# A change to a kernel

A Trainium2 kernel in raw Bass for eight cores. Each change is traced through the code before it is run; then its result is given, and at the end why.

## The inputs

From the reference program:

~~~python
kernel_name = 'mk_flamingo_gated_d1_seqx_r4_1bb2ea'
~~~

The reference program's inputs, by name, type and shape, before any split over the cores:

~~~text
x: float32 [4, 512, 256]
ctx_1024: float32 [4, 1601, 256]
g_xattn: float32 [1]
g_ffn: float32 [1]
L0_xattn_wq: float32 [256, 256]
L0_xattn_bq: float32 [256]
L0_xattn_wk: float32 [256, 256]
L0_xattn_bk: float32 [256]
L0_xattn_wv: float32 [256, 256]
L0_xattn_bv: float32 [256]
L0_xattn_wo: float32 [256, 256]
L0_xattn_bo: float32 [256]
L0_ffn_Wr: float32 [256, 8]
L0_ffn_br: float32 [8]
L0_ffn_W1: float32 [8, 256, 1024]
L0_ffn_b1: float32 [8, 1024]
L0_ffn_W2: float32 [8, 1024, 256]
L0_ffn_b2: float32 [8, 256]
~~~

## The kernel

This version passes the check below. Parts that the changes do not touch are left out, as marked.

~~~python
import concourse.bass as bass
from concourse import mybir
from contextlib import ExitStack
fp32 = mybir.dt.float32
f32r = mybir.dt.float32r
bf16 = mybir.dt.bfloat16
ALU = mybir.AluOpType
ACT = mybir.ActivationFunctionType
AX = mybir.AxisListType
NCORES = 8
H = 16
def flamingo_rows(nc, x, ctxT, wq, wk, wv, wo, cols, rows, ident_in, Wr, W1, W2, b2, out):
    S, D = x.shape
    T = ctxT.shape[1]
    E, F = W1.shape[0], W1.shape[2]
    DK = D // H
    KT = D // 128
    ST = S // 128
    FT = F // 128
    EPS = 1e-5
    THRESH = 1e-9
    TW = T + T % 2
    NCH = 4
    CHUNK = [0] + [TW - (NCH - 1 - c) * (TW // NCH // 2 * 2) for c in range(NCH)]
    CW = max(CHUNK[c + 1] - CHUNK[c] for c in range(NCH))
    HALF_AT = CHUNK[NCH // 2]
    TP = 128
    TN = -(-T // TP)
    KPARTS = (0, 0, 1)
    QPARTS = (0, 1, 0)
    NB = len(KPARTS)
    SLOTS = 4
    HR_ = DK * SLOTS
    MAX_HI, MAX_LO = NB, SLOTS + NB
    HG = 2
    NG = H // HG
    GP = 128 // (HG * DK)
    STRIP = 32
    VC = DK + 1
    PAR = 128 // (HG * STRIP)
    STEPS = -(-TN // PAR)
    PR = 4
    BK, BQ, BV, B1 = 0, KT, 2 * KT, 3 * KT
    NCOLS = 3 * KT + E * FT
    BO, BR, GX, GF = 0, D, D + E, D + E + 1
    NROWS = D + E + 2
    def tile_rows(n):
        return min(TP, T - n * TP)
    def step_tiles(step):
        return range(PAR * step, min(PAR * step + PAR, TN))
    def chunk(c):
        return slice(CHUNK[c], CHUNK[c + 1])
    def width(c):
        return CHUNK[c + 1] - CHUNK[c]
    def real_width(c):
        return min(CHUNK[c + 1], T) - CHUNK[c]
    with ExitStack() as es:
        def buf(stack, name, shape, dt=fp32):
            return stack.enter_context(nc.sbuf_tensor(name, shape, dt))
        sems = {}
        def S_(name):
            if name not in sems:
                sems[name] = es.enter_context(nc.semaphore(name))
            return sems[name]
        psum = es.enter_context(nc.psum_tensor("psum", [128, 8 * 512], fp32))
# ... lines 66 to 70 left out
        ident_r = buf(es, "ident_r", [128, 128], f32r)
# ... lines 72 to 124 left out
        NKEEP = 1
        HR = 4
        att = ExitStack()
        k_st = buf(att, "k_st", [128, NG, TW], f32r)
        q_st = buf(att, "q_st", [128, NG, S], f32r)
# ... lines 130 to 137 left out
        HEAD = [("k", 0, 0), ("k", 1, 0), ("x",), ("v", 0), ("q",), ("k", 0, 1), ("k", 0, 2), ("k", 0, 3), ("v", 1),
                ("k", 1, 1)]
        REST = [("k", 1, 2), ("v", 2), ("k", 1, 3), ("v", 3), ("v", 4), ("v", 5), ("v", 6)]
        JOBS = HEAD + REST
        NJ = len(JOBS)
        RING = 4
        job_at = {job: i for i, job in enumerate(JOBS)}
        LOWS = [job for job in JOBS if job[0] != "v"]
        low_at = {job: i for i, job in enumerate(LOWS)}
        def wait_low(eng, job):
            eng.wait_ge(S_("low_made"), low_at[job] + 1)
        def stack_k(eng, g, first, end, done):
            m, hp = divmod(g, GP)
            eng.wait_ge(S_("rows_set"), g + 2)
            for j in range(NB):
                eng.dma_start(k_st[j:128:SLOTS, g, CHUNK[first]:CHUNK[end]].bitcast(fp32),
                              kp[KPARTS[j]][hp:128:GP, m, CHUNK[first]:CHUNK[end]].bitcast(fp32))\
                   .then_inc(S_(done), 16)
        def stack_q(eng, m):
            eng.wait_ge(S_("rows_set"), 1)
            for j in range(NB):
                eng.dma_start(q_st[j:128:SLOTS, GP * m:GP * m + GP, :].bitcast(fp32),
                              qp[QPARTS[j]][:, m, :].bitcast(fp32))\
                   .then_inc(S_(f"q_in{m}"), 16)
        def wait_k(eng, g, c):
            eng.wait_ge(S_("k_in_first" if g == 0 and c < NCH // 2 else f"k_in{g}"), 16 * NB)
        def wait_q(eng, m):
            eng.wait_ge(S_(f"q_in{m}"), 16 * NB)
        def ring_bank(job):
            return bank[4 + job_at[job] % RING]
        UNITS = ST * NCH
        LEAD, TURN_AFTER = 4, 2
        def units(g, first, end):
            order = [(st, c) for c in range(NCH) for st in range(ST)]
            return [("unit", g, *u, i) for i, u in enumerate(order)][first:end] if g < NG else []
        def with_turn(g, more):
            return more + units(g + 1, 0, TURN_AFTER) + [("turn", g)] + units(g + 1, TURN_AFTER, LEAD)
        PRO = with_turn(0, units(0, 0, UNITS))
        PRO_STEPS, todo = [], list(REST)
        for i, item in enumerate(PRO):
            PRO_STEPS.append(("item", item))
            if (i % 2 == 1 or item == ("turn", 0)) and todo:
                PRO_STEPS.append(("job", todo.pop(0)))
        assert not todo
        LOW_LAG = 2
        PRO_READS, waiting = [], []
        for at, (kind, what) in enumerate(PRO_STEPS):
            if kind == "job" and what in low_at:
                waiting.append((at + LOW_LAG, what))
            if kind == "item":
                PRO_READS.append(what)
            while waiting and waiting[0][0] <= at:
                PRO_READS.append(("low", waiting.pop(0)[1]))
        assert not waiting
        ITEM_PLAN = ((1, 1), (0, 1), (0, 0), (1, 0), (1, 1), (1, 0), (1, 1))
        NORM_AT, TURNED_AT = 2, 5
        GK = NG // KT
        def group_items(g):
            queue = with_turn(g + 1, units(g + 1, LEAD, UNITS)) if g + 1 < NG else []
            steps = []
            for first, second in ITEM_PLAN:
                steps.append((queue[:first], queue[first:first + second]))
                queue = queue[first + second:]
            assert not queue
            if g:
                steps[NORM_AT][0].insert(0, ("output", g - 1))
                if g % GK == 0:
                    steps[TURNED_AT][1].append(("attn", g // GK - 1))
            return steps
        ITEMS = [group_items(g) for g in range(NG)]
        THROUGH = PRO + [item for steps in ITEMS for first, second in steps for item in first + second] \
            + [("output", NG - 1), ("attn", KT - 1)]
        pos_of = {item: i for i, item in enumerate(THROUGH)}
        LAST_OUTPUT = pos_of["output", NG - 1]
        def slot_of(item):
            return slot[0] if pos_of[item] >= LAST_OUTPUT else slot[pos_of[item] % 2]
        def score_bank(gs, h):
            return bank[4 + (HG * gs + h) % 3]
        def slot_needs(item):
            p = pos_of[item]
            return p if p >= LAST_OUTPUT else p - 1
        def ctx_lo(eng, c):
            eng.wait_ge(S_("c_hi"), c + 1)
            eng.tensor_tensor(cT_lo[:, :, chunk(c)], ctx_raw[:, :, chunk(c)], cT_hi[:, :, chunk(c)].bitcast(fp32),
                              ALU.subtract).then_inc(S_("c_lo_side" if c in C_SIDE else "c_lo"), 1)
        C_SIDE = (1, 2)
        def wait_ctx(eng, c):
            side = sum(b <= c for b in C_SIDE)
            if side:
                eng.wait_ge(S_("c_lo_side"), side)
            eng.wait_ge(S_("c_lo"), c + 1 - side)
        SPLIT_STEPS = 2
        def split_maxima(eng):
            return [
                lambda: eng.tensor_copy(mpad[:, :, :, MAX_HI], mx[:, :, :]),
                lambda: eng.tensor_tensor(mpad[:, :, :, MAX_LO], mx[:, :, :], mpad[:, :, :, MAX_HI].bitcast(fp32),
                                          ALU.subtract)]
        LAG_V = 1
        PV_AFTER = [[gs - LAG_V] if gs >= LAG_V else [] for gs in range(NG * STEPS)]
        PIECES = 8
        LO_PIECES = 4
        W_FIRST = 2
        LO_FIRST = NG - LO_PIECES
        NH = E * FT
        LAG = 3
        WARM_START, WARM_TURN, WARM_NORM, WARM_SPLIT = 80, 7, 32, 4
        ROUTE_AT = 4
        GATE_STEPS = 22
        ROOT_STEP = 11
        GATES_AT = 19
        ADD_AT = {max(GATES_AT + 5 + e, 0 if e < NKEEP else (e + 1) * FT + LAG + 1): e for e in range(E - 1)}
        def expert_out(e, i):
            return bank[(3, 1)[i]][:, 0:D] if e == E - 1 else bank[2 + e % 2][:, D * i:D * i + D]
        def hi_piece(e, q):
            dst = (w1 if q < PIECES // 2 else w2)[e % 2][0]
            src = (w1_raw if q < PIECES // 2 else w2_raw)[e % 2]
            n = KT * F // (PIECES // 2)
            o = q % (PIECES // 2) * n
            return [t.rearrange("p a b -> p (a b)")[:, o:o + n] for t in (dst, src)]
        def lo_part(e, q):
            dst, raw = hi_piece(e, q)
            n = KT * F // (PIECES // 2)
            o = q % (PIECES // 2) * n
            lo = (w1 if q < PIECES // 2 else w2)[e % 2][1].rearrange("p a b -> p (a b)")[:, o:o + n]
            return lo, raw, dst
        def wait_lo(eng, e, second):
            if e == 0:
                eng.wait_ge(S_("we_lo_first"), LO_PIECES if second else LO_PIECES // 2)
            else:
                eng.wait_ge(S_("we_lo"), (e - 1) * PIECES + (PIECES if second else PIECES // 2))
        def lo_piece(e, q):
            i = 0 if q < LO_PIECES // 2 else 1
            n = KT * F // (LO_PIECES // 2)
            o = q % (LO_PIECES // 2) * n
            return [t.rearrange("p a b -> p (a b)")[:, o:o + n]
                    for t in ((w1, w2)[i][e % 2][1], (w1_raw, w2_raw)[i][e % 2], (w1, w2)[i][e % 2][0])]
        with nc.Block() as block:
            @block.sync
            def _(eng):
                def load_chunk(c):
                    end = min(CHUNK[c + 1], T)
                    eng.dma_start(ctx_raw[:, :, CHUNK[c]:end],
                                  ctxT[:, CHUNK[c]:end].rearrange("(k p) t -> p k t", p=128))\
                       .then_inc(S_(f"ctx_in{c}"), 16)
                def load_w(n, w):
                    eng.dma_start(w_raw[n][:, :, :], w.rearrange("(k p) n -> p k n", p=128))\
                       .then_inc(S_(f"w{n}_in"), 16)
                def load_expert(e):
                    if e >= 2:
                        wait_lo(eng, e - 2, False)
                    eng.dma_start(w1_raw[e % 2][:, :, :], W1[e, :, :].rearrange("(k p) f -> p k f", p=128))\
                       .then_inc(S_(f"w1_in{e % 2}"), 16)
                    if e >= 2:
                        wait_lo(eng, e - 2, True)
                    eng.dma_start(w2_raw[e % 2][:, :, :], W2[e, :, :].rearrange("(f p) d -> p f d", p=128))\
                       .then_inc(S_(f"w2_in{e % 2}"), 16)
# ... lines 294 to 333 left out
            def _(eng):
# ... lines 335 to 344 left out
                def set_rows(g):
                    eng.memset(k_st[:, g, :].bitcast(fp32), -1.0).then_inc(S_("rows_set"), 1)
                eng.memset(q_st[:, :, :].bitcast(fp32), 0.0).then_inc(S_("rows_set"), 1)
                for g in range(2):
                    set_rows(g)
                eng.wait_ge(S_("half_made"), 1)
                def inverse_deviation(n):
                    eng.wait_ge(S_("var_made"), n + 1)
                    eng.tensor_tensor(rstd[:, :], vpe[:, :], neg_half[:, :], ALU.pow).then_inc(S_("rstd_made"), 1)
                def weight_lo(n):
                    eng.wait_ge(S_(f"w{n}_hi"), 1)
                    eng.tensor_tensor(w_lo[n][:, :, :], w_raw[n][:, :, :], w_hi[n][:, :, :].bitcast(fp32),
                                      ALU.subtract).then_inc(S_(f"w{n}_split"), 1)
# ... lines 358 to 360 left out
                eng.wait_ge(S_("ident_in"), 16)
                eng.tensor_copy(ident_r[:, :], ident[:, :]).then_inc(S_("ident_made"), 1)
                eng.tensor_tensor(fold[:, :], ident[:, 0:HG * STRIP], ident[:, HG * STRIP:128], ALU.add)\
                   .then_inc(S_("ident_made"), 1)
# ... lines 365 to 367 left out
                def expert_lo(e, q):
                    dst, raw, hi = lo_piece(e, q)
                    eng.wait_ge(S_("we_hi"), e * PIECES + (q + 1) * PIECES // LO_PIECES)
                    eng.tensor_tensor(dst, raw, hi.bitcast(fp32), ALU.subtract).then_inc(S_("we_lo_first"), 1)
# ... lines 372 to 383 left out
            def _(eng):
                def weight_hi(n):
                    eng.wait_ge(S_(f"w{n}_in"), 16)
                    eng.activation(w_hi[n][:, :, :], w_raw[n][:, :, :], ACT.Copy).then_inc(S_(f"w{n}_hi"), 1)
                def ctx_hi(c):
                    eng.wait_ge(S_(f"ctx_in{c}"), 16)
                    if c == NCH - 1:
                        eng.wait_ge(S_("pad_made"), 1)
                    eng.activation(cT_hi[:, :, chunk(c)], ctx_raw[:, :, chunk(c)], ACT.Copy).then_inc(S_("c_hi"), 1)
                def evacuate(job):
                    at = job_at[job]
                    src = ring_bank(job)
                    eng.wait_ge(S_("proj_made"), at + 1)
                    if job[0] == "x":
                        eng.activation(xT_hi[:, :, :].rearrange("p k s -> p (k s)"), src, ACT.Copy)\
                           .then_inc(S_("proj_read"), 1)
                    elif job[0] == "v":
                        tiles = range(2 * job[1], min(2 * job[1] + 2, TN))
                        r = tile_rows(tiles[-1])
                        eng.wait_ge(S_("v_init"), 1)
                        eng.activation(
                            v_sb[0:r, tiles[0]:tiles[-1] + 1, :, 0:DK].rearrange("p n h c -> p (n h) c"),
                            src[0:r, 0:D * len(tiles)].rearrange("p (n c) -> p n c", c=DK), ACT.Copy)\
                           .then_inc(S_("proj_read"), 1)
                    else:
                        if job[0] == "k":
                            _, m, c = job
                            places = [(0, width(c), kp[0][:, m, chunk(c)], BK + m)]
                        else:
                            places = [(S * m, S, qp[0][:, m, :], BQ + m) for m in range(KT)]
                        for o, w, dst, b in places:
                            last = eng.activation(dst, src[:, o:o + w], ACT.Identity, bias=cols_c[:, b:b + 1])
                        last.then_inc(S_("proj_read"), 1)
                ctx_hi(0)
                weight_hi("k")
                weight_hi("q")
                eng.wait_ge(S_("cols_in"), 16)
                evacuate(("k", 0, 0))
                weight_hi("v")
                evacuate(("k", 1, 0))
                ctx_hi(1)
                evacuate(("x",))
                ctx_hi(2)
                evacuate(("v", 0))
                ctx_hi(3)
                evacuate(("q",))
                for job in JOBS[job_at["k", 0, 1]:]:
                    evacuate(job)
                    if job == ("v", 2):
                        weight_hi("o")
                        eng.wait_ge(S_("late_in"), 48)
                        eng.activation(tg[:, :], rows_b[:, GX:GX + 2], ACT.Tanh).then_inc(S_("tanh_made"), 1)
                        eng.activation(wr_hi[:, :, :], wr_raw[:, :, :], ACT.Copy).then_inc(S_("wr_hi"), 1)
                def expert_hi(e, q):
                    dst, raw = hi_piece(e, q)
                    eng.wait_ge(S_(f"w{1 if q < PIECES // 2 else 2}_in{e % 2}"), (e // 2 + 1) * 16)
                    if e >= 2:
                        eng.wait_ge(S_("h_made" if q < PIECES // 2 else "y_made"), (e - 1) * FT)
                    eng.activation(dst, raw, ACT.Copy).then_inc(S_("we_hi"), 1)
                def copy_output(g):
                    eng.wait_ge(S_("pv_step"), (g + 1) * STEPS)
                    if g:
                        eng.wait_ge(S_("slot_made"), pos_of["output", g - 1] + 1)
                    eng.activation(o_sb[:, :], pv_acc[:, 0:S], ACT.Copy).then_inc(S_("o_copied"), 1)
                def attn_hi(k):
                    eng.wait_ge(S_("slot_made"), pos_of["attn", k] + 1)
                    eng.activation(aT_hi[:, k, :], slot_of(("attn", k))[:, 0:S], ACT.Identity,
                                   bias=cols_c[:, BV + k:BV + k + 1]).then_inc(S_("attn_hi"), 1)
                piece = 0
                for g in range(NG):
                    for step in range(STEPS):
                        gs = g * STEPS + step
                        eng.wait_ge(S_("scores_made"), gs + 1)
                        tiles = step_tiles(step)
                        r = tile_rows(tiles[0])
                        for h in range(HG):
                            eng.activation(prob[gs % PR][0:r, 0:len(tiles), h, :],
                                           score_bank(gs, h)[0:r, 0:S * len(tiles)]
                                           .rearrange("p (n s) -> p n s", s=S), ACT.Exp, scale=float(DK) ** -0.5)\
                               .then_inc(S_("exp_made"), 1)
                        for item in ITEMS[g][step][1]:
                            if item[0] == "attn":
                                attn_hi(item[1])
                        if g and step == LAG_V - 1:
                            copy_output(g - 1)
                        if g >= W_FIRST and step % 2 == 0 and piece < PIECES:
                            expert_hi(0, piece)
                            piece += 1
                copy_output(NG - 1)
                attn_hi(KT - 1)
                for k in range(KT):
                    eng.wait_ge(S_("y_turned"), k + 1)
                    eng.activation(xT_hi[:, k, :], bank[k][:, 0:S], ACT.Copy).then_inc(S_("y_hi"), 1)
                def keep(e):
                    eng.wait_ge(S_("y_made"), (e + 1) * FT)
                    eng.activation(y_keep[e][:, :, :].rearrange("p i d -> p (i d)"), bank[2 + e % 2], ACT.Copy)\
                       .then_inc(S_("y_kept"), 1)
                for j in range(NH):
# ... lines 482 to 492 left out
                    if e + 1 < E:
                        expert_hi(e + 1, f)
                    if f == LAG + 1 and 1 <= e <= NKEEP:
                        keep(e - 1)
            @block.vector
            def _(eng):
                def row_stats(n):
                    for i in range(ST):
                        last = eng.bn_stats(stats[:, i, :], x_sb[:, i, :])
                    last.then_inc(S_("bn_made"), 1)
                    eng.wait_ge(S_("bn_made"), n + 1)
                    for i in range(ST):
                        last = eng.bn_aggr(mv[:, i, :], stats[:, i, :])
                    last.then_inc(S_("stats_made"), 1)
                    eng.wait_ge(S_("stats_made"), n + 1)
                    eng.tensor_scalar(vpe[:, :], mv[:, :, 1], EPS, None, ALU.add).then_inc(S_("var_made"), 1)
                def normalise(n):
                    eng.wait_ge(S_("rstd_made"), n + 1)
                    for i in range(ST):
                        eng.tensor_scalar(xn[:, i, :], x_sb[:, i, :], mv[:, i, 0:1], rstd[:, i:i + 1],
                                          ALU.subtract, ALU.mult).then_inc(S_("xn_made"), 1)
                def low_part(job):
                    src = ring_bank(job)
                    eng.wait_ge(S_("proj_read"), job_at[job] + 1)
                    if job[0] == "x":
                        last = eng.tensor_tensor(xT_lo[:, :, :].rearrange("p k s -> p (k s)"), src,
                                                 xT_hi[:, :, :].rearrange("p k s -> p (k s)").bitcast(fp32),
                                                 ALU.subtract)
                    else:
# ... lines 522 to 526 left out
                        for o, w, dst, hi, b in places:
                            last = eng.scalar_tensor_tensor(dst, src[:, o:o + w], cols_c[:, b:b + 1],
                                                            hi.bitcast(fp32), ALU.add, ALU.subtract)
                    last.then_inc(S_("low_made"), 1)
                eng.memset(warm_bf[:, :], 0.0).then_inc(S_("warm_set"), 1)
# ... lines 532 to 542 left out
                eng.tensor_tensor(w_lo["v"][:, :, :], w_raw["v"][:, :, :], w_hi["v"][:, :, :].bitcast(fp32),
                                  ALU.subtract).then_inc(S_("wv_split"), 1)
                low_part(("k", 0, 0))
                low_part(("k", 1, 0))
                low_part(("x",))
                ctx_lo(eng, 3)
                for job in LOWS[low_at["q",]:]:
                    if job in HEAD:
                        low_part(job)
                def prepare_routes():
                    eng.wait_ge(S_("tanh_made"), 1)
                    eng.wait_ge(S_("wr_hi"), 1)
                    eng.tensor_tensor(wr_lo[:, :, :], wr_raw[:, :, :], wr_hi[:, :, :].bitcast(fp32), ALU.subtract)\
                       .then_inc(S_("wr_split"), 1)
                    eng.tensor_scalar(br_half[:, :], rows_b[:, BR:BR + E], 0.5, None, ALU.mult)\
                       .then_inc(S_("br_halved"), 1)
                def maximum(g, st, c, u):
                    item = ("unit", g, st, c, u)
                    eng.wait_ge(S_("slot_made"), pos_of[item] + 1)
                    if u == 0 and g >= 2:
                        eng.wait_ge(S_("mx_made"), g - 1)
                    eng.tensor_reduce(mx2[:, g % 2, st, :, c],
                                      slot_of(item).rearrange("p (h t) -> p h t", h=HG)[:, :, 0:real_width(c)],
                                      AX.X, ALU.max).then_inc(S_("slot_read"), 1)
                    if u == UNITS - 1:
                        eng.wait_ge(S_("slot_read"), pos_of[item] + 1)
                        if g > 1:
                            eng.wait_ge(S_("late_m_step"), (g - 1) * SPLIT_STEPS)
                        eng.tensor_reduce(mx[:, :, :], mx2[:, g % 2, :, :, :], AX.X, ALU.max).then_inc(S_("mx_made"), 1)
                    if g == 0 and u == UNITS - 1:
                        eng.wait_ge(S_("mx_made"), 1)
                        eng.wait_ge(S_("mpad_zero"), 1)
                        for i, step in enumerate(split_maxima(eng)):
                            step().then_inc(S_("m_step"), 1)
                            if i + 1 < SPLIT_STEPS:
                                eng.wait_ge(S_("m_step"), i + 1)
                def maxima_in(g):
                    item = ("turn", g)
                    eng.wait_ge(S_("slot_made"), pos_of[item] + 1)
                    eng.tensor_tensor(q_st[:, g, :], slot_of(item)[:, 0:S], q_st[:, g, :].bitcast(fp32), ALU.add)\
                       .then_inc(S_("slot_read"), 1)
                    if g == 0:
                        prepare_routes()
                def divide(g):
                    item = ("output", g)
                    eng.wait_ge(S_("slot_made"), pos_of[item] + 1)
                    turned = slot_of(item)[:, 0:ST * HG * STRIP].rearrange("p (i h c) -> p i h c", i=ST, h=HG)
                    eng.reciprocal(rec[:, :, :], turned[:, :, :, DK]).then_inc(S_("rec_made"), 1)
                    eng.wait_ge(S_("rec_made"), g + 1)
                    eng.tensor_tensor(
                        a_st[:, :, g * HG * DK:(g + 1) * HG * DK].rearrange("p i (h c) -> p i h c", h=HG),
                        turned[:, :, :, 0:DK],
                        rec[:, :, :].rearrange("p i (h a) -> p i h a", a=1).broadcast_to([128, ST, HG, DK]),
                        ALU.mult).then_inc(S_("slot_read"), 1)
                def attn_lo(k):
                    item = ("attn", k)
                    eng.wait_ge(S_("attn_hi"), k + 1)
                    eng.scalar_tensor_tensor(aT_lo[:, k, :], slot_of(item)[:, 0:S], cols_c[:, BV + k:BV + k + 1],
                                             aT_hi[:, k, :].bitcast(fp32), ALU.add, ALU.subtract)\
                       .then_inc(S_("slot_read"), 1)
                READ = dict(unit=maximum, turn=maxima_in, low=low_part, output=divide, attn=attn_lo)
                for kind, *more in PRO_READS + THROUGH[len(PRO):]:
                    if (kind, *more) == ("output", NG - 1):
                        eng.scalar_tensor_tensor(
                            xn[:, :, :], rows_b[:, BO:BO + D].rearrange("p (a d) -> p a d", a=1)
                            .broadcast_to([128, ST, D]), tg[:, 0:1], x_sb[:, :, :], ALU.mult, ALU.add)\
                           .then_inc(S_("residual_made"), 1)
                    READ[kind](*more)
                eng.wait_ge(S_("o_projected"), 1)
                eng.wait_ge(S_("residual_made"), 1)
                eng.scalar_tensor_tensor(x_sb[:, :, :].rearrange("p i d -> p (i d)"), bank[2], tg[:, 0:1],
                                         xn[:, :, :].rearrange("p i d -> p (i d)"), ALU.mult, ALU.add)\
                   .then_inc(S_("x2_made"), 1)
                eng.wait_ge(S_("x2_made"), 1)
                row_stats(1)
                normalise(1)
                for k in range(KT):
                    eng.wait_ge(S_("y_hi"), k + 1)
                    eng.tensor_tensor(xT_lo[:, k, :], bank[k][:, 0:S], xT_hi[:, k, :].bitcast(fp32), ALU.subtract)\
                       .then_inc(S_("y_lo"), 1)
                def expert_lo(e, q):
                    dst, raw, hi = lo_part(e, q)
                    eng.wait_ge(S_("we_hi"), e * PIECES + q + 1)
                    eng.tensor_tensor(dst, raw, hi.bitcast(fp32), ALU.subtract).then_inc(S_("we_lo"), 1)
                def hidden_parts(j):
# ... lines 628 to 636 left out
                    if j % 2:
                        eng.wait_ge(S_("h_hi_odd"), j // 2 + 1)
                    else:
                        eng.wait_ge(S_("h_hi_even"), j // 2 + 1)
                        eng.wait_ge(S_("relu_made"), j + 1)
# ... lines 642 to 645 left out
                def gate_steps():
# ... lines 647 to 650 left out
                    eng.scalar_tensor_tensor(xs[:, :, :], bank[1][:, 0:ST * E].rearrange("p (i e) -> p i e", i=ST), 0.5,
                                             br_half[:, :].rearrange("p (a e) -> p a e", a=1)
                                             .broadcast_to([128, ST, E]), ALU.mult, ALU.add).then_inc(step, 1)
                    yield
                    eng.wait_ge(step, 1)
                    for i in range(ST):
                        eng.max(ranked[:, i, :], xs[:, i, :]).then_inc(step, 1)
                    yield
                    eng.wait_ge(step, 3)
# ... lines 660 to 667 left out
                    eng.tensor_tensor_scan(sums[:, :, :, :].rearrange("p a i e -> p (a i e)"),
                                           carry[:, :, :, :].rearrange("p a i e -> p (a i e)"),
                                           powers[:, :, :, :].rearrange("p a i e -> p (a i e)"), 0.0,
                                           ALU.mult, ALU.add).then_inc(step, 1)
                    yield
                    eng.wait_ge(step, 6)
# ... lines 674 to 682 left out
                    eng.wait_ge(step, 9)
                    eng.tensor_scalar(zz[:, :, :], zz[:, :, :], 1.0, 0.0, ALU.add, ALU.max).then_inc(step, 1)
                    yield
                    eng.wait_ge(step, 10)
# ... lines 687 to 696 left out
                    eng.wait_ge(step, 13)
                    eng.tensor_reduce(tau[:, :, :], tau_k[:, :, :], AX.X, ALU.max).then_inc(step, 1)
                    yield
                    eng.wait_ge(step, 14)
                    eng.tensor_tensor(tau[:, :, :], tau[:, :, :], ranked[:, :, 0:1], ALU.add).then_inc(step, 1)
                    yield
                    eng.wait_ge(step, 15)
# ... lines 704 to 710 left out
                    eng.wait_ge(step, 17)
                    eng.tensor_reduce(total[:, :, :], z2[:, :, :], AX.X, ALU.add).then_inc(step, 1)
                    yield
                    eng.wait_ge(step, 18)
# ... lines 715 to 724 left out
                    eng.wait_ge(step, 21)
                    eng.tensor_scalar(gate[:, :, :], gate[:, :, :], tg[:, 1:2], None, ALU.mult).then_inc(step, 1)
                    yield
                gates_in_steps = gate_steps()
                def gates_on(j):
                    if j >= ROUTE_AT:
                        next(gates_in_steps, None)
                def copy_gates():
                    eng.wait_ge(S_("gates_turned"), 1)
                    eng.tensor_copy(gT[:, :], bank[1][0:E, 0:S]).then_inc(S_("gT_made"), 1)
                def bias_rows():
                    eng.wait_ge(S_("bias_made"), 1)
                    eng.tensor_tensor(x_sb[:, :, :].rearrange("p i d -> p (i d)"),
                                      x_sb[:, :, :].rearrange("p i d -> p (i d)"), bank[0], ALU.add)\
                       .then_inc(S_("x_added"), ST)
                def add_expert(e, i, src):
                    eng.wait_ge(S_("x_added"), ST * e + i + 1)
                    op = eng.scalar_tensor_tensor(x_sb[:, i, :], src, gate[:, i, e:e + 1], x_sb[:, i, :],
                                                  ALU.mult, ALU.add)
                    op.then_inc(S_("x_added"), 1)
                def add_kept(e):
                    eng.wait_ge(S_("y_kept"), e + 1)
                    for i in range(ST):
                        add_expert(e, i, y_keep[e][:, i, :])
                def add_rows(e):
                    eng.wait_ge(S_("y_made"), (e + 1) * FT)
                    for i in range(ST):
                        add_expert(e, i, expert_out(e, i))
# ... lines 753 to 773 left out
            def _(eng):
                def stay_warm(n, dst, rows):
                    for _ in range(n):
                        last = eng.matmul(dst[:, 0:rows.shape[1]], rows[:, 0:128], rows, start=True, stop=True)
                    return last
                def three(out_ap, lhs, rhs, clear=True):
                    n = 0
                    for k in range(KT):
                        for a, c in ((0, 0), (0, 1), (1, 0)):
                            op = eng.matmul(out_ap, lhs(a, k), rhs(c, k), start=(n == 0 and clear),
                                            stop=(n == 3 * KT - 1), skip_group_check=True)
                            n += 1
                    return op
                def project(job):
                    at = job_at[job]
                    dst = ring_bank(job)
                    if at >= RING:
                        eng.wait_ge(S_("proj_read"), at - RING + 1)
                        if JOBS[at - RING] in low_at:
                            wait_low(eng, JOBS[at - RING])
                    if job[0] == "k":
                        _, m, c = job
                        eng.wait_ge(S_("wk_split"), 1)
                        wait_ctx(eng, c)
                        last = three(dst[:, 0:width(c)],
                                     lambda a, k: (w_hi, w_lo)[a]["k"][:, k, 128 * m:128 * m + 128],
                                     lambda a, k: (cT_hi, cT_lo)[a][:, k, chunk(c)])
                    elif job[0] == "x":
                        eng.wait_ge(S_("ident_in"), 16)
                        for i in range(ST):
                            eng.wait_ge(S_("xn_made"), i + 1)
                            for k in range(KT):
                                last = eng.transpose(dst[:, S * k + 128 * i:S * k + 128 * i + 128],
                                                     xn[:, i, 128 * k:128 * k + 128], ident[:, :])
                    elif job[0] == "q":
                        eng.wait_ge(S_("wq_split"), 1)
                        wait_low(eng, ("x",))
                        for m in range(KT):
                            last = three(dst[:, S * m:S * m + S],
                                         lambda a, k: (w_hi, w_lo)[a]["q"][:, k, 128 * m:128 * m + 128],
                                         lambda a, k: (xT_hi, xT_lo)[a][:, k, :], clear=(m == 0))
                    else:
                        eng.wait_ge(S_("wv_split"), 1)
                        last_row = min(2 * TP * (job[1] + 1), TW)
                        wait_ctx(eng, next(c for c in range(NCH) if CHUNK[c + 1] >= last_row))
                        for t, n in enumerate(range(2 * job[1], min(2 * job[1] + 2, TN))):
                            r = tile_rows(n)
                            last = three(dst[0:r, D * t:D * t + D],
                                         lambda a, k: (cT_hi, cT_lo)[a][:, k, n * TP:n * TP + r],
                                         lambda a, k: (w_hi, w_lo)[a]["v"][:, k, :], clear=(t == 0))
                    last.then_inc(S_("proj_made"), 1)
                def wait_slot(item):
                    if slot_needs(item) > 0:
                        eng.wait_ge(S_("slot_read"), slot_needs(item))
                def max_unit(g, st, c, u):
                    item = ("unit", g, st, c, u)
                    if u == 0:
                        wait_q(eng, g // GP)
                    if u % (UNITS // 2) == 0:
                        wait_k(eng, g, c)
                    wait_slot(item)
                    for h in range(HG):
                        rows = slice(HR_ * h, HR_ * h + HR_)
                        last = eng.matmul(slot_of(item)[:, 512 * h:512 * h + width(c)],
                                          q_st[rows, g, 128 * st:128 * st + 128], k_st[rows, g, chunk(c)],
                                          start=True, stop=True)
                    last.then_inc(S_("slot_made"), 1)
                def turn_max(g):
                    item = ("turn", g)
                    eng.wait_ge(S_("ident_made"), 2)
                    if g == 0:
                        eng.wait_ge(S_("m_step"), SPLIT_STEPS)
                    else:
                        eng.wait_ge(S_("late_m_step"), g * SPLIT_STEPS)
                    wait_slot(item)
                    for i in range(ST):
                        last = eng.matmul(slot_of(item)[:, 128 * i:128 * i + 128],
                                          mpad[:, i, :, :].rearrange("p h r -> p (h r)"), ident_r[:, :],
                                          start=True, stop=True)
                    last.then_inc(S_("slot_made"), 1)
                def turn_output(g):
                    item = ("output", g)
                    eng.wait_ge(S_("o_copied"), g + 1)
                    wait_slot(item)
                    w = HG * STRIP
                    for i in range(ST):
                        last = eng.matmul(slot_of(item)[:, w * i:w * i + w], o_sb[:, 128 * i:128 * i + 128],
                                          fold[:, :], start=True, stop=True)
                    last.then_inc(S_("slot_made"), 1)
                def turn_attn(k):
                    item = ("attn", k)
                    eng.wait_ge(S_("slot_read"), pos_of["output", GK * k + GK - 1] + 1)
                    wait_slot(item)
                    for i in range(ST):
                        last = eng.transpose(slot_of(item)[:, 128 * i:128 * i + 128],
                                             a_st[:, i, 128 * k:128 * k + 128], ident[:, :])
                    last.then_inc(S_("slot_made"), 1)
                MAKE = dict(unit=max_unit, turn=turn_max, output=turn_output, attn=turn_attn)
                eng.wait_ge(S_("warm_set"), 1)
                stay_warm(WARM_START, bank[0], warm_bf[:, :])
                for job in HEAD:
                    project(job)
                for kind, what in PRO_STEPS:
                    if kind == "job":
                        project(what)
                    else:
                        MAKE[what[0]](*what[1:])
                def scores(gs):
                    g, step = divmod(gs, STEPS)
                    if gs:
                        eng.wait_ge(S_("exp_made"), HG * gs - 1)
                    for t, n in enumerate(step_tiles(step)):
                        for h in range(HG):
                            rows = slice(HR_ * h, HR_ * h + HR_)
                            last = eng.matmul(score_bank(gs, h)[0:tile_rows(n), S * t:S * t + S],
                                              k_st[rows, g, n * TP:n * TP + tile_rows(n)], q_st[rows, g, :],
                                              start=(t == 0), stop=True, skip_group_check=True)
                    last.then_inc(S_("scores_made"), 1)
                def weigh_v(gs):
                    g, step = divmod(gs, STEPS)
                    if step == 0 and g:
                        eng.wait_ge(S_("o_copied"), g)
                    eng.wait_ge(S_("exp_made"), HG * (gs + 1))
                    for n in step_tiles(step):
                        for h in range(HG):
                            o = STRIP * (HG * (n % PAR) + h)
                            last = eng.matmul(pv_acc[o:o + VC, 0:S], v_sb[0:tile_rows(n), n, g * HG + h, :],
                                              prob[gs % PR][0:tile_rows(n), n % PAR, h, :],
                                              start=(n < PAR), stop=(n >= TN - PAR))
                    last.then_inc(S_("pv_step"), 1)
                def out_project(k):
                    eng.wait_ge(S_("attn_hi"), k + 1)
                    for a, c in ((0, 0), (0, 1), (1, 0)):
                        if a == 1:
                            eng.wait_ge(S_("slot_read"), pos_of["attn", k] + 1)
                        for i in range(ST):
                            last = eng.matmul(bank[2][:, D * i:D * i + D],
                                              (aT_hi, aT_lo)[a][:, k, 128 * i:128 * i + 128],
                                              (wo_hi, wo_lo)[c][:, k, :],
                                              start=(k == 0 and i == 0 and (a, c) == (0, 0)),
                                              stop=(k == KT - 1 and a == 1), skip_group_check=True)
                    return last
                eng.wait_ge(S_("proj_read"), NJ)
                for gs in range(NG * STEPS):
                    g, step = divmod(gs, STEPS)
                    if step == 0:
                        eng.wait_ge(S_("slot_read"), pos_of["turn", g] + 1)
                    scores(gs)
                    for item in ITEMS[g][step][0]:
                        MAKE[item[0]](*item[1:])
                    for done in PV_AFTER[gs]:
                        weigh_v(done)
                    for item in ITEMS[g][step][1]:
                        MAKE[item[0]](*item[1:])
                eng.wait_ge(S_("slot_read"), LAST_OUTPUT)
                eng.wait_ge(S_("wo_split"), 1)
                for gs in range(sum(PV_AFTER, [])[-1] + 1, NG * STEPS):
                    weigh_v(gs)
                warm_rows = wo_hi[:, 0, :]
                turn_output(NG - 1)
                for k in range(KT - 1):
                    out_project(k)
                turn_attn(KT - 1)
                stay_warm(WARM_TURN, bank[3], warm_rows)
                out_project(KT - 1).then_inc(S_("o_projected"), 1)
                stay_warm(WARM_NORM, bank[3], warm_rows)
                for i in range(ST):
# ... lines 941 to 946 left out
                def hidden(j):
                    e, f = divmod(j, FT)
                    if f == 0:
                        wait_lo(eng, e, False)
                    if j >= 4:
                        eng.wait_ge(S_("relu_made"), j - 3)
                    passes = [(k, a, c) for c in range(2) for k in range(KT) for a in range(2 - c)]
                    for n, (k, a, c) in enumerate(passes):
                        if j == 0:
                            eng.wait_ge(S_("y_lo" if c else "y_hi"), k + 1)
                        last = eng.matmul(bank[4 + j % 4][:, 0:S], w1[e % 2][a][:, k, 128 * f:128 * f + 128],
                                          (xT_hi, xT_lo)[c][:, k, :], start=(n == 0), stop=(n == len(passes) - 1),
                                          skip_group_check=True)
                    last.then_inc(S_("h_made"), 1)
                def expert_rows(j):
                    e, f = divmod(j, FT)
                    if f == 0:
                        wait_lo(eng, e, True)
                        if e >= 2:
                            if e - 2 < NKEEP:
# ... lines 967 to 980 left out
                def route():
                    eng.wait_ge(S_("wr_split"), 1)
                    three(bank[0][0:E, 0:S], lambda a, k: (wr_hi, wr_lo)[a][:, k, :],
                          lambda a, k: (xT_hi, xT_lo)[a][:, k, :]).then_inc(S_("routed"), 1)
                def turn_logits():
                    eng.wait_ge(S_("logits_copied"), 1)
                    for i in range(ST):
                        last = eng.transpose(bank[1][:, E * i:E * i + E], gT[:, 128 * i:128 * i + 128],
                                             ident[0:E, 0:E])
                    last.then_inc(S_("logits_turned"), 1)
                def turn_gates():
                    eng.wait_ge(S_("gate_step"), GATE_STEPS)
                    for i in range(ST):
                        last = eng.transpose(bank[1][0:E, 128 * i:128 * i + 128], gate[:, i, :], ident[:, :])
                    last.then_inc(S_("gates_turned"), 1)
                def gated_bias():
                    eng.wait_ge(S_("gT_made"), 1)
                    for i in range(ST):
                        last = eng.matmul(bank[0][:, D * i:D * i + D], gT[:, 128 * i:128 * i + 128], b2_sb[:, :],
                                          start=(i == 0), stop=True, skip_group_check=True)
                    last.then_inc(S_("bias_made"), 1)
# ... lines 1002 to 1015 left out
def kernel(**inputs):
# ... lines 1017 to 1021 left out
    B, S, D = x.shape
    E, F = a["L0_ffn_b1"].shape
    DK = D // H
    PAIRS = 128 // DK // 2
    per_batch = NCORES // B
    rows_of = S // per_batch
    def across_heads(w):
        lead = w.shape[:-1]
        return np.moveaxis(w.reshape(*lead, D // 128, PAIRS, 2, DK), -3, -1).reshape(*lead, D)
    def columns(v):
        return v.reshape(-1, 128).T
# ... lines 1033 to 1049 left out
    args = {name[3:]: nc.dram_tensor(name, value.shape, mybir.dt.from_np(value.dtype), kind="ExternalInput").ap()
            for name, value in maps[0].items()}
    out = nc.dram_tensor("out", (rows_of, D), fp32, kind="ExternalOutput").ap()
# ... lines 1053 to 1057 left out
~~~

## The check

Each version is built for the chip and then run in the instruction-level simulator with its race detector on. The run must end, and the outputs must be finite and agree with the reference within bounds. A version can fail by a data race, a semaphore race, a deadlock, NaN or inf, wrong values, a read of memory that it has not written, or a refusal by the build. The simulator fills memory that was never written with NaN and refuses most reads of bytes that still belong to an earlier tile.

## Change 1, to the kernel above

~~~diff
--- before.py
+++ after.py
@@ -213,9 +213,14 @@
             return slot[0] if pos_of[item] >= LAST_OUTPUT else slot[pos_of[item] % 2]
         def score_bank(gs, h):
             return bank[4 + (HG * gs + h) % 3]
+        def reads(p):
+            return sum(item[0] != "turn" for item in THROUGH[:max(p, 0)])
         def slot_needs(item):
             p = pos_of[item]
-            return p if p >= LAST_OUTPUT else p - 1
+            return reads(p if p >= LAST_OUTPUT else p - 1)
+        def turn_there(item):
+            p = pos_of[item]
+            return THROUGH[p - 2][1] if 2 <= p < LAST_OUTPUT and THROUGH[p - 2][0] == "turn" else None
         def ctx_lo(eng, c):
             eng.wait_ge(S_("c_hi"), c + 1)
             eng.tensor_tensor(cT_lo[:, :, chunk(c)], ctx_raw[:, :, chunk(c)], cT_hi[:, :, chunk(c)].bitcast(fp32),
@@ -427,7 +432,14 @@
                 evacuate(("v", 0))
                 ctx_hi(3)
                 evacuate(("q",))
-                for job in JOBS[job_at["k", 0, 1]:]:
+                def maxima_in(g):
+                    eng.wait_ge(S_("slot_made"), pos_of["turn", g] + 1)
+                    eng.activation(q_st[:, g, :], slot_of(("turn", g))[:, 0:S], ACT.Copy).then_inc(S_("q_added"), 1)
+                later = [what for _, what in PRO_STEPS if what in job_at or what == ("turn", 0)]
+                for job in JOBS[job_at["k", 0, 1]:len(HEAD)] + later:
+                    if job == ("turn", 0):
+                        maxima_in(0)
+                        continue
                     evacuate(job)
                     if job == ("v", 2):
                         weight_hi("o")
@@ -461,9 +473,11 @@
                                            score_bank(gs, h)[0:r, 0:S * len(tiles)]
                                            .rearrange("p (n s) -> p n s", s=S), ACT.Exp, scale=float(DK) ** -0.5)\
                                .then_inc(S_("exp_made"), 1)
-                        for item in ITEMS[g][step][1]:
+                        for item in ITEMS[g][step][0] + ITEMS[g][step][1]:
                             if item[0] == "attn":
                                 attn_hi(item[1])
+                            if item[0] == "turn":
+                                maxima_in(item[1])
                         if g and step == LAG_V - 1:
                             copy_output(g - 1)
                         if g >= W_FIRST and step % 2 == 0 and piece < PIECES:
@@ -565,7 +579,7 @@
                                       slot_of(item).rearrange("p (h t) -> p h t", h=HG)[:, :, 0:real_width(c)],
                                       AX.X, ALU.max).then_inc(S_("slot_read"), 1)
                     if u == UNITS - 1:
-                        eng.wait_ge(S_("slot_read"), pos_of[item] + 1)
+                        eng.wait_ge(S_("slot_read"), reads(pos_of[item] + 1))
                         if g > 1:
                             eng.wait_ge(S_("late_m_step"), (g - 1) * SPLIT_STEPS)
                         eng.tensor_reduce(mx[:, :, :], mx2[:, g % 2, :, :, :], AX.X, ALU.max).then_inc(S_("mx_made"), 1)
@@ -576,13 +590,6 @@
                             step().then_inc(S_("m_step"), 1)
                             if i + 1 < SPLIT_STEPS:
                                 eng.wait_ge(S_("m_step"), i + 1)
-                def maxima_in(g):
-                    item = ("turn", g)
-                    eng.wait_ge(S_("slot_made"), pos_of[item] + 1)
-                    eng.tensor_tensor(q_st[:, g, :], slot_of(item)[:, 0:S], q_st[:, g, :].bitcast(fp32), ALU.add)\
-                       .then_inc(S_("slot_read"), 1)
-                    if g == 0:
-                        prepare_routes()
                 def divide(g):
                     item = ("output", g)
                     eng.wait_ge(S_("slot_made"), pos_of[item] + 1)
@@ -600,14 +607,17 @@
                     eng.scalar_tensor_tensor(aT_lo[:, k, :], slot_of(item)[:, 0:S], cols_c[:, BV + k:BV + k + 1],
                                              aT_hi[:, k, :].bitcast(fp32), ALU.add, ALU.subtract)\
                        .then_inc(S_("slot_read"), 1)
-                READ = dict(unit=maximum, turn=maxima_in, low=low_part, output=divide, attn=attn_lo)
+                READ = dict(unit=maximum, low=low_part, output=divide, attn=attn_lo)
                 for kind, *more in PRO_READS + THROUGH[len(PRO):]:
                     if (kind, *more) == ("output", NG - 1):
                         eng.scalar_tensor_tensor(
                             xn[:, :, :], rows_b[:, BO:BO + D].rearrange("p (a d) -> p a d", a=1)
                             .broadcast_to([128, ST, D]), tg[:, 0:1], x_sb[:, :, :], ALU.mult, ALU.add)\
                            .then_inc(S_("residual_made"), 1)
-                    READ[kind](*more)
+                    if kind != "turn":
+                        READ[kind](*more)
+                    elif more == [0]:
+                        prepare_routes()
                 eng.wait_ge(S_("o_projected"), 1)
                 eng.wait_ge(S_("residual_made"), 1)
                 eng.scalar_tensor_tensor(x_sb[:, :, :].rearrange("p i d -> p (i d)"), bank[2], tg[:, 0:1],
@@ -825,6 +835,8 @@
                 def wait_slot(item):
                     if slot_needs(item) > 0:
                         eng.wait_ge(S_("slot_read"), slot_needs(item))
+                    if turn_there(item) is not None:
+                        eng.wait_ge(S_("q_added"), turn_there(item) + 1)
                 def max_unit(g, st, c, u):
                     item = ("unit", g, st, c, u)
                     if u == 0:
@@ -841,15 +853,17 @@
                 def turn_max(g):
                     item = ("turn", g)
                     eng.wait_ge(S_("ident_made"), 2)
+                    wait_slot(item)
+                    eng.matmul(slot_of(item)[:, 0:S], ident_r[:, :], q_st[:, g, :], start=True, stop=False,
+                               skip_group_check=True)
                     if g == 0:
                         eng.wait_ge(S_("m_step"), SPLIT_STEPS)
                     else:
                         eng.wait_ge(S_("late_m_step"), g * SPLIT_STEPS)
-                    wait_slot(item)
                     for i in range(ST):
                         last = eng.matmul(slot_of(item)[:, 128 * i:128 * i + 128],
                                           mpad[:, i, :, :].rearrange("p h r -> p (h r)"), ident_r[:, :],
-                                          start=True, stop=True)
+                                          start=False, stop=True, skip_group_check=True)
                     last.then_inc(S_("slot_made"), 1)
                 def turn_output(g):
                     item = ("output", g)
@@ -862,7 +876,7 @@
                     last.then_inc(S_("slot_made"), 1)
                 def turn_attn(k):
                     item = ("attn", k)
-                    eng.wait_ge(S_("slot_read"), pos_of["output", GK * k + GK - 1] + 1)
+                    eng.wait_ge(S_("slot_read"), reads(pos_of["output", GK * k + GK - 1] + 1))
                     wait_slot(item)
                     for i in range(ST):
                         last = eng.transpose(slot_of(item)[:, 128 * i:128 * i + 128],
@@ -905,7 +919,7 @@
                     eng.wait_ge(S_("attn_hi"), k + 1)
                     for a, c in ((0, 0), (0, 1), (1, 0)):
                         if a == 1:
-                            eng.wait_ge(S_("slot_read"), pos_of["attn", k] + 1)
+                            eng.wait_ge(S_("slot_read"), reads(pos_of["attn", k] + 1))
                         for i in range(ST):
                             last = eng.matmul(bank[2][:, D * i:D * i + D],
                                               (aT_hi, aT_lo)[a][:, k, 128 * i:128 * i + 128],
@@ -917,7 +931,7 @@
                 for gs in range(NG * STEPS):
                     g, step = divmod(gs, STEPS)
                     if step == 0:
-                        eng.wait_ge(S_("slot_read"), pos_of["turn", g] + 1)
+                        eng.wait_ge(S_("q_added"), g + 1)
                     scores(gs)
                     for item in ITEMS[g][step][0]:
                         MAKE[item[0]](*item[1:])
@@ -925,7 +939,7 @@
                         weigh_v(done)
                     for item in ITEMS[g][step][1]:
                         MAKE[item[0]](*item[1:])
-                eng.wait_ge(S_("slot_read"), LAST_OUTPUT)
+                eng.wait_ge(S_("slot_read"), reads(LAST_OUTPUT))
                 eng.wait_ge(S_("wo_split"), 1)
                 for gs in range(sum(PV_AFTER, [])[-1] + 1, NG * STEPS):
                     weigh_v(gs)
~~~

### Trace

1. The diff, hunk by hunk.
 - `reads(p)` counts non-turn items of `THROUGH[:p]`; `slot_needs` is wrapped in it; `turn_there` names a turn two positions back.
 - ScalarE gets `maxima_in`: PSUM slot to `q_st[:, g, :]`, incrementing the new semaphore `q_added`. Its evacuation list becomes the rest of HEAD plus `later`.
 - The ScalarE group loop scans both item lists and runs turns.
 - VectorE's last-unit wait is recounted; its `maxima_in` goes, and its item loop skips turns but keeps `prepare_routes`.
 - `wait_slot` gains a `q_added` wait.
 - `turn_max` first multiplies `ident_r` by `q_st`, then adds `mpad` with `start=False`.
 - Waits in `turn_attn`, `out_project`, the group loop and before the tail are recounted or moved to `q_added`.

2. Sizes. `bank[2][:, D*i:D*i+D]` together with `JOBS` and `ITEM_PLAN` fits KT = 2, D = 256, ST = 2, S = 256. Then DK = 16, HR_ = 64, NG = 8, GP = 4, GK = 4, UNITS = 8, STEPS = 7. A slot spans two banks; a turn uses columns 0:256 of its first bank.

3. Does the ScalarE prologue follow the order in which TensorE makes things? PRO is units 0..7 of group 0, two units of group 1, turn 0 at position 10, and two more units. Jobs follow items 1, 3, 5, 7, 9, 10 and 11. So `later` is k12, v2, k13, v3, v4, turn 0, v5, v6. TensorE projects v4, makes turn 0, then projects v5. Both agree, and `JOBS[5:10] + later` covers every remaining job once.

4. Can turn 0 lock the prologue? ScalarE waits for `slot_made` >= 11. TensorE's turn waits for `reads(9)` = 9 and `m_step` >= 2. VectorE reaches `m_step` after unit 7. Before that, `low k12` needs `proj_read` 11, already evacuated; `low k13` falls after unit 7 and needs 13, evacuated before the turn. After the turn, v5 needs `proj_read` 12 and v6 needs 13 plus k13's low part: all precede the turn. VectorE's `prepare_routes` waits for `tanh_made` and `wr_hi`, which ScalarE makes after v2, also before the turn. No cycle.

5. Is the recounted `slot_read` exact? VectorE increments once each in `maximum`, `divide` and `attn_lo`, in THROUGH order. For item p the need is `reads(p - 1)`, which includes the read of p-2 when that is no turn. Position 0 gives `reads(-1)` = 0; position 2 gives 1; position 13, the first unit of group 0's steps, needs `reads(12)` = 11: positions 0..11 without the turn. When p-2 is a turn, as at position 12, `q_added` >= 1 is added. Older slot users were awaited by earlier items on the same TensorE queue.

6. What about the last turn? In group 6 the queue is four units and turn 7, which falls in step 4. Group 7 has only output 6, so output 7 = LAST_OUTPUT stands two positions after turn 7, and `turn_there` returns None there. Could output 7 overwrite the slot while ScalarE still reads it? At group 7 step 0, TensorE runs `eng.wait_ge(S_("q_added"), g + 1)`, that is 8, long before `turn_output(7)`. That read is closed. Output 7 itself needs `reads(LAST_OUTPUT)`, which counts output 6, and attn 1 counts output 7.

7. Middle trip, group 4 step 5. TensorE: scores, turn 5, weigh, attn 0. ScalarE: two exps, turn 5 (from list [0]), then `attn_hi(0)` (from list [1]). The order matches. In step 6 the first unit is two after the turn and needs `q_added` 6; ScalarE supplies it after turn 5, waiting only on TensorE work already issued. For ordinary groups the second unit of step 6 plays that part. The next `scores` waits for exps that precede or do not depend on it. No cycle.

8. Does turn g depend on GpSimd through ScalarE? TensorE waits for `late_m_step`; its producer is in left-out lines. ScalarE now stands at the turn instead of running ahead. GpSimd's `expert_lo` waits for `we_hi`, whose expert-0 pieces are issued in groups 2 and 3; `LO_FIRST` = 4 suggests later consumption. The order of that loop and any wait it makes on `slot_read` are not printed, so this cannot be closed fully; `slot_made` keeps its old count.

9. Is `q_st` ready for the new TensorE read? `max_unit` at u = 0 did `wait_q(eng, g // GP)`, covering memset and DMAs, and all units of g precede turn g. `ident_r` is covered by `ident_made` >= 2, waited first. ScalarE's later overwrite waits for `slot_made` of the turn, incremented by the last matmul. The Trainium skill's TensorE page says matmuls start and complete in program order, so the identity read and all units of g are finished.

10. Does the accumulation hold? The identity matmul has `start=True`, writing 256 columns over 128 partitions. By the PSUM page `first_mm` clears the bank's bits and sets those of written columns; the two `start=False` matmuls then add at 0:128 and 128:256. Nothing else is issued between them on TensorE, waits aside. The output is 1 KiB, inside one bank.

11. Are the values the same? Identity times `q_st` gives `q_st`. Rows in slot 3 are zero from the memset, since DMAs write slots 0..2; `mpad` puts maxima at 3 and 7 per head, slot 3 of two dimensions. Each sum therefore has one zero side. The split parts go through f32r as they already do in the scores. Writing to f32r by `ACT.Copy` suits ScalarE with a PSUM source and SBUF output.

12. Readers of the new `q_st`: `scores(g)` follows `q_added` >= g+1, from one engine's monotonic increments. No other wait can be met by a different increment.

13. Bank conflicts: ScalarE reads the turn's slot while VectorE reads the other slot, and TensorE's next writer of that slot waits for `q_added`. Distinct banks hold throughout. The slot hand-over back to VectorE needs no wait beyond `slot_made`, which follows the write.

14. Removed VectorE wait on the turn: who relied on it? `mpad`'s next writer is in left-out code for later groups; the DVE write happens only for g = 0, before the turn. `mx` reuse keeps `late_m_step`, and the last-unit count `reads(pos + 1)` equals the increments VectorE has issued by then, for group 0: 8.

15. Weighing: no fault follows from the printed lines. The riskiest new access is ScalarE's read of turn 7 before output 7 takes the slot, closed by the `q_added` wait at group 7. The remaining doubt is an unseen `slot_read` wait. The forecast is a pass.

Verdict before the run: it passes the check (chance of passing: 86 in 100).

### Result

The version passed the check. It also gave the right result on a Trainium2 chip.

## Why change 1 passed

A near version deadlocked:

~~~text
DeadlockException: Deadlock detected!
simulate(): machine quiescent with 27 timeline(s) still parked — deadlock:
  core 0 I-1003: parked on SemWait { wait: SyncWait { sync_type: semaphore, id: 157, ant_name: Some("slot_made"), wait_mode: sem_ge_imm, wait_value: Some(1), wait_reg: None }, receive_overhead_ns: 7 }
  core 0 I-1917: parked on SemWait { wait: SyncWait { sync_type: semaphore, id: 180, ant_name: Some("slot_read"), wait_mode: sem_ge_imm, wait_value: Some(73), wait_reg: None }, receive_overhead_ns: 29 }
[cut]
~~~

From that version to this one:

~~~diff
--- before.py
+++ after.py
@@ -215,5 +215,5 @@
             return bank[4 + (HG * gs + h) % 3]
         def reads(p):
-            return sum(item[0] != "turn" for item in THROUGH[:p])
+            return sum(item[0] != "turn" for item in THROUGH[:max(p, 0)])
         def slot_needs(item):
             p = pos_of[item]
~~~

The place most easily broken is the first item, at position 0. `slot_needs` calls `reads(p - 1)`, that is `reads(-1)`, where the old code gave -1 and the guard `if slot_needs(item) > 0` in `wait_slot` skipped the wait. The printed `THROUGH[:max(p, 0)]` makes the slice empty, so the need is 0 and the wait is still skipped.

The near version has `THROUGH[:p]`. In Python, `[:-1]` drops only the last entry. THROUGH holds 64 units, 8 turns, 8 outputs and 2 attn items, 82 in all; without its last entry and its 8 turns, 73 remain. The message shows exactly `slot_read` with wait value 73. The other printed wait is `slot_made` for 1, the first increment, which only the first item can give. The message names no engine, but by the code the wait for 73 is TensorE's in `wait_slot` before unit 0 and the wait for 1 is VectorE's in `maximum` for unit 0: VectorE must read before `slot_read` can rise, and TensorE must write before VectorE reads. That ring is the deadlock, and it follows from the code's indexing together with the message.

Other items get counts of reads that end two positions back or earlier, or one position back from the last output on, so they ask for nothing ahead of themselves. A turn two positions back is covered by the added `q_added` wait in `wait_slot`, except before the last output, where `turn_there` gives None and the `q_added` wait at the start of group 7 covers turn 7.

The trace in hindsight. The deciding step is 5: "Position 0 gives `reads(-1)` = 0", which holds only through `max(p, 0)`; the trace passed it in a clause, and the closing step chose the turn 7 hand-over as riskiest instead. Step 1 is inexact: it gives the slice as `THROUGH[:p]`, which is the near version's text, where the printed line has `THROUGH[:max(p, 0)]`. Recounted: turn 0 stands at position 10 and needs 9 reads, position 13 needs 11, turn 7 stands at 78 and the last output at 80. Steps 8 and 14 rested on left-out code; the pass settles their doubt about a hang or a race in the simulator, and the reported right result on a chip stands beside it.

To carry over. When a wait value that was an index becomes a count over a list slice, evaluate it at the first item: a negative index that a `> 0` guard used to skip becomes a slice of nearly the whole list, and the wait then asks for increments that come only after it.
